# A change to a kernel

A Trainium2 kernel in Tile for eight cores. Each change is traced through the code before it is run; then its result is given, and at the end why.

## The inputs

From the reference program:

~~~python
kernel_name = 'mk_adj_resnorm_d2_adj_256_fabafa'
def setup_float32(seed: int = 0):
    np.random.seed(seed)
    _w = jnp.asarray
    def _rec_inputs():
        import jax
        import jax.numpy as jnp
        _gk = jax.random.key(0)
        x = -0.0002928 + 1 * jax.random.normal(jax.random.fold_in(_gk, 1), (16, 1024, 256), jnp.float32)
        _a = jax.random.bernoulli(jax.random.fold_in(_gk, 2), 0.03125, (1024, 1024))
        _a = jnp.logical_or(_a, jnp.swapaxes(_a, -1, -2))
        _a = jnp.logical_or(_a, jnp.eye(1024, dtype=bool))
        _af = _a.astype(jnp.float32)
        _af = _af * jax.random.uniform(jax.random.fold_in(_gk, 3), (1024, 1024), jnp.float32, 0.05, 5.06092)
        adj = _af
        return x, adj
    x, adj = _rec_inputs()
    def _L0_gnn_setup():
        import jax, jax.numpy as jnp
        import numpy as np
        HEADS = 4
        key = jax.random.key(0)
        k1, k2, k3 = jax.random.split(key, 3)
        B, N, C = (16, 1024, 256)
        x = jax.random.normal(k1, (B, N, C), dtype=jnp.float32)
        para = jnp.ones((1, C, 32, 32), dtype=jnp.float32)
        adj = jax.random.normal(k2, (N, N), dtype=jnp.float32)
        kv_w = jax.random.normal(k3, (C, 2 * C), dtype=jnp.float32) * 0.02
        return {'x': x, 'para': para, 'adj': adj, 'kv_w': kv_w}
    _L0_gnn_all = _L0_gnn_setup()
    _L0_gnn_in = {k: v for k, v in _L0_gnn_all.items() if k in ('para', 'kv_w', )}
    del _L0_gnn_all
    def _L1_gnn_setup():
        import jax, jax.numpy as jnp
        import numpy as np
        EPS = 1e-05
        def _batchnorm(x, gamma, beta):
            mu = jnp.mean(x, axis=0)
            var = jnp.var(x, axis=0)
            return (x - mu) * jax.lax.rsqrt(var + EPS) * gamma + beta
        key = jax.random.key(0)
        ks = jax.random.split(key, 4)
        b, n, d, h, o = (32, 2048, 256, 512, 256)
        features = jax.random.normal(ks[0], (b, n, d), dtype=jnp.float32)
        A = jax.random.uniform(ks[1], (n, n), dtype=jnp.float32)
        lim1 = float(np.sqrt(6.0 / (d + h)))
        W1 = jax.random.uniform(ks[2], (h, d), minval=-lim1, maxval=lim1, dtype=jnp.float32)
        b1 = jnp.zeros((h,), jnp.float32)
        lim2 = float(np.sqrt(6.0 / (h + o)))
        W2 = jax.random.uniform(ks[3], (o, h), minval=-lim2, maxval=lim2, dtype=jnp.float32)
        b2 = jnp.zeros((o,), jnp.float32)
        g1 = jnp.ones((h,), jnp.float32)
        be1 = jnp.zeros((h,), jnp.float32)
        g2 = jnp.ones((o,), jnp.float32)
        be2 = jnp.zeros((o,), jnp.float32)
        return {'features': features, 'A': A, 'W1': W1, 'b1': b1, 'g1': g1, 'be1': be1, 'W2': W2, 'b2': b2, 'g2': g2, 'be2': be2}
    _L1_gnn_all = _L1_gnn_setup()
    _L1_gnn_in = {k: v for k, v in _L1_gnn_all.items() if k in ('W1', 'b1', 'g1', 'be1', 'W2', 'b2', 'g2', 'be2', )}
    del _L1_gnn_all
    return {
        "x": x,
        "adj": adj,
        "L0_gnn_para": _L0_gnn_in["para"],
        "L0_gnn_kv_w": _L0_gnn_in["kv_w"],
        "L1_gnn_W1": _L1_gnn_in["W1"],
        "L1_gnn_b1": _L1_gnn_in["b1"],
        "L1_gnn_g1": _L1_gnn_in["g1"],
        "L1_gnn_be1": _L1_gnn_in["be1"],
        "L1_gnn_W2": _L1_gnn_in["W2"],
        "L1_gnn_b2": _L1_gnn_in["b2"],
        "L1_gnn_g2": _L1_gnn_in["g2"],
        "L1_gnn_be2": _L1_gnn_in["be2"],
    }
def setup_inputs():
    return {k: jnp.asarray(v).astype(jnp.bfloat16) for k, v in setup_float32(0).items()}
~~~

## The kernel

This version passes the check below. Parts that the changes do not touch are left out, as marked.

~~~python
from contextlib import ExitStack
import numpy as np
from concourse import bass, dve_ops, mybir
from concourse.kernels.custom_comms.operand import DstId, remote_transfer
from concourse.libnrt import (
    TRN2_NUM_CORES_PER_NODE,
    PhysicalAddress,
    get_dma_mask_from_physical,
    logical_to_physical_core_id,
)
from concourse.masks import make_identity
NODE = TRN2_NUM_CORES_PER_NODE
BF = mybir.dt.bfloat16
F32 = mybir.dt.float32
ACT = mybir.ActivationFunctionType
ALU = mybir.AluOpType
AX = mybir.AxisListType
B = 2
N = 1024
C = 256
T = 8
H = 4
HD = 64
HID = 512
EPS = 1e-5
FMAX = 3.4028234e38
DEN_LO, DEN_HI = 1e-20, 1e30
SM_SCALE = 1.0 * (1.0 + 1e-6) / (np.sqrt(HD) + 1e-6)
PIECES = (2, 2, 4, 4, 4)
WARM1 = 18
BUDGET, BUDGET1 = 520, 640
FILL = 700
def input_shard_spec():
    return {"x": (("core_a", "core_b", "hbm"), None, None)}
def kernel(tc, ins, outs):
# ... lines 36 to 38 left out
    ET = mybir.EngineType
    with tc.sbuf_pool(name="keep", bufs=1) as keep, ExitStack() as pstack, ExitStack() as astack:
# ... lines 41 to 44 left out
        def misc(shape=(128, 512)):
            if spare:
                return spare["pool"].tile(list(shape), F32, name="bank")
            return psm.tile(list(shape), F32, name="misc")
        def xtile():
            return psx.tile([128, 2, 512], F32, name="X")
        def otile():
            return pso.tile([128, 2, 512], F32, name="O")
        ident = keep.tile([128, 128], BF, name="ident")
        make_identity(nc, ident[:])
        eps_t = keep.tile([128, 1], F32, name="eps_t")
        nc.vector.memset(eps_t[:], EPS)
        x1 = keep.tile([128, B, T, C], BF, name="x1")
        W1T = keep.tile([128, 2, HID], BF, name="W1T")
        W2T = keep.tile([128, 4, C], BF, name="W2T")
        g1 = keep.tile([128, 4], BF, name="g1")
        be1 = keep.tile([128, 4], BF, name="be1")
        g2 = keep.tile([128, 2], BF, name="g2")
        be2 = keep.tile([128, 2], BF, name="be2")
        hraw = keep.tile([128, 4, B, N], BF, name="hraw")
        st1 = keep.tile([128, 4, 5, 3], F32, name="st1")
        nc.gpsimd.memset(st1[:], float(N))
        with tc.sbuf_pool(name="early", bufs=1) as ep, tc.sbuf_pool(name="work", bufs=2) as wp:
            xs = ep.tile([128, B, T, C], BF, name="xs")
            xT = ep.tile([128, B, 2, N], BF, name="xT")
            adj = ep.tile([128, T, N], BF, name="adj")
            AT = ep.tile([128, T, N], BF, name="AT")
            para = ep.tile([128, 2, N], BF, name="para")
            kvw = ep.tile([128, 2, 2 * C], BF, name="kvw")
            kT = ep.tile([128, B, 2, N], BF, name="kT")
            qT = ep.tile([128, B, 2, N], BF, name="qT")
            va = ep.tile([128, B, T, H, HD + 1], BF, name="va")
            att = ep.tile([128, B, T, C], BF, name="att")
            fs = ep.tile([128, B, T, C], BF, name="fs")
            aggT = ep.tile([128, B, 2, N], BF, name="aggT")
            drow = ep.tile([128, N], F32, name="drow")
            rec = ep.tile([128, B, 4, 2, 2, 2], F32, name="rec")
            nrec = B * 4 * 2 * 2 * 2
            okay = ep.tile([128, nrec], F32, name="okay")
            okn = ep.tile([128, 1], F32, name="okn")
            unsafe = ep.tile([1, 1], mybir.dt.int32, name="unsafe")
# ... lines 86 to 106 left out
            invc = ep.tile([128, 128], BF, name="invc")
            nc.vector.memset(invc[:], 1.0 / C)
            onec = ep.tile([128, 1], BF, name="onec")
# ... lines 110 to 112 left out
            mhalf = ep.tile([128, T], F32, name="mhalf")
            nc.vector.memset(mhalf[:], -0.5)
            ones_f = ep.tile([128, 128], F32, name="ones_f")
            nc.gpsimd.memset(ones_f[:], 1.0)
            nc.gpsimd.memset(va[:, :, :, :, HD : HD + 1], 1.0)
            cn = ep.tile([128, B, T], F32, name="cn")
            ncn = ep.tile([128, B, T], F32, name="ncn")
            nc1 = ep.tile([128, T], F32, name="nc1")
            crow, chalf, W = {}, {}, {}
            SLOT1 = (0, 1, 2, 0, 3, 1, 2, 0)
            def utile(t):
                return hraw[:, t % 4, :, :].rearrange("p b n -> p (b n)").bitcast(F32)
            def utile1(t):
                return utile(SLOT1[t])
            def mm(out_ap, lhsT, rhs, start, stop):
                nc.tensor.matmul(out_ap, lhsT=lhsT, rhs=rhs, start=start, stop=stop)
            def rowmean(ps_ap, b, hf):
                for k in range(2):
                    mm(ps_ap, invc[:], xT[:, b, k, hf * 512 : (hf + 1) * 512], k == 0, k == 1)
            def colmean(pc, b, neg):
                for t in range(T):
                    for k in range(2):
                        mm(
                            pc[:, t : t + 1], xT[:, b, k, t * 128 : (t + 1) * 128], invc[:, 0:1],
                            t == 0 and k == 0, t == T - 1 and k == 1,
                        )
                nc.vector.tensor_copy(cn[:, b, :], pc[:, 0:T])
                nc.vector.tensor_scalar(out=ncn[:, b, :], in0=pc[:, 0:T], scalar1=neg, scalar2=None, op0=ALU.mult)
            def q_evac(b, ct, n0, n1, ps_ap):
                nc.vector.custom_op(
                    dve_ops.TENSOR_MUL_SAT, out=qT[:, b, ct, n0:n1], in0=ps_ap, in1=para[:, ct, n0:n1], s0=FMAX, s1=0.0
                )
            def kT_mm(ps_ap, b, hp, n0, n1):
                for k in range(2):
                    mm(ps_ap, kvw[:, k, hp * 128 : (hp + 1) * 128], xT[:, b, k, n0:n1], k == 0, k == 1)
            def v_piece(b, t2):
                ps = misc((128, 2, C))
                for i in range(2):
                    for k in range(2):
                        mm(
                            ps[:, i, :], xT[:, b, k, (2 * t2 + i) * 128 : (2 * t2 + i + 1) * 128],
                            kvw[:, k, C : 2 * C], i == 0 and k == 0, i == 1 and k == 1,
                        )
                evac(va[:, b, 2 * t2 : 2 * t2 + 2, :, 0:HD], ps[:].rearrange("p t (h d) -> p t h d", h=H))
                yield 526
            def kT_piece(b, hp, hf):
                ps = misc()
                kT_mm(ps[:], b, hp, hf * 512, hf * 512 + 512)
                evac(kT[:, b, hp, hf * 512 : hf * 512 + 512], ps[:])
                yield 526
            def u0_abs(t):
                u = utile(t)
                nc.scalar.activation(out=u, in_=crow[0][:], func=ACT.Abs, bias=ncn[:, 0, t : t + 1])
                return u, -1.0, 0.0
            def u0_min(t):
                u = utile(t)
                nc.vector.scalar_tensor_tensor(
                    out=u, in0=crow[0][:], scalar=cn[:, 0, t : t + 1], in1=chalf[0][:], op0=ALU.min, op1=ALU.subtract
                )
                return u, 2.0, ncn[:, 0, t : t + 1]
            def w0_sig(u, sc, bias):
                sg = wp.tile([128, N], BF, name="sg", bufs=4)
                nc.scalar.activation(out=sg[:], in_=u, func=ACT.Sigmoid, scale=sc, bias=bias)
                return sg
            def w0_mult(t, sg, eng):
                W[0, t] = wp.tile([128, N], BF, name="W", bufs=9)
                eng.tensor_tensor(out=W[0, t][:], in0=sg[:], in1=adj[:, t, :], op=ALU.mult)
            U1 = {}
            def u1_tile(t, how):
                u = utile1(t)
                if how == "pool":
                    nc.gpsimd.tensor_scalar(
                        out=u, in0=crow[1][:], scalar1=cn[:, 1, t : t + 1], scalar2=2.0, op0=ALU.min, op1=ALU.mult
                    )
                    nc.gpsimd.tensor_tensor(out=u, in0=u, in1=crow[1][:], op=ALU.subtract)
                    U1[t] = (u, 0.5, ncn[:, 1, t : t + 1])
                else:
                    nc.scalar.activation(out=u, in_=crow[1][:], func=ACT.Abs, bias=nc1[:, t : t + 1])
                    U1[t] = (u, -0.5, 0.0)
            deg = ep.tile([128, T], F32, name="deg")
            dinv = ep.tile([128, T], F32, name="dinv")
            nd = fs[:, 1, 0:4, :].rearrange("p t (a c) -> p (t a) c", a=2)
            ddm = aggT[:, 1, :, :].rearrange("p d n -> p (d n)").bitcast(F32).rearrange("p (t c) -> p t c", t=T)
            noti = ep.tile([128, 128], BF, name="noti")
            nc.gpsimd.tensor_scalar(out=noti[:], in0=ident[:], scalar1=-1.0, scalar2=1.0, op0=ALU.mult, op1=ALU.add)
            def diag_blocks():
                for t in range(T):
                    blk = AT[:, t, t * 128 : (t + 1) * 128]
                    nc.gpsimd.tensor_tensor(out=nd[:, t, :], in0=blk, in1=noti[:], op=ALU.mult)
                for t in range(T):
                    blk = AT[:, t, t * 128 : (t + 1) * 128]
                    nc.gpsimd.tensor_tensor(out=blk, in0=blk, in1=ident[:], op=ALU.add)
            def degrees():
                pd = misc()
                for t in range(T):
                    for k in range(T):
                        mm(pd[:, t : t + 1], adj[:, k, t * 128 : (t + 1) * 128], onec[:], t == 0 and k == 0, False)
                    for k in range(T):
                        src = nd[:, t, :] if k == t else AT[:, k, t * 128 : (t + 1) * 128]
                        mm(pd[:, t : t + 1], src, onec[:], False, t == T - 1 and k == T - 1)
                    yield 460
                nc.vector.tensor_scalar(out=deg[:], in0=pd[:, 0:T], scalar1=1.0, scalar2=None, op0=ALU.add)
                nc.gpsimd.tensor_tensor(out=dinv[:], in0=deg[:], in1=mhalf[:], op=ALU.pow)
                fill.extend([(0, None)] * 3 + [(1600, dinv_diagonals)])
            def dinv_diagonals():
                for t in range(T):
                    nc.vector.tensor_scalar(
                        out=ddm[:, t, :], in0=ident[:], scalar1=dinv[:, t : t + 1], scalar2=None, op0=ALU.mult
                    )
                dd_done.append(1)
            dd_done = []
            def drow_piece(hf):
                pr = misc()
                for i in range(4):
                    mm(pr[:, i * 128 : (i + 1) * 128], ones_f[:], ddm[:, 4 * hf + i, :], i == 0, i == 3)
                    if i % 2:
                        yield 500
                sl = slice(hf * 512, (hf + 1) * 512)
                nc.vector.tensor_copy(drow[:, sl], pr[:])
            def g1_piece(ct, hf):
                ps = misc()
                sl = slice(hf * 512, (hf + 1) * 512)
                for t in range(T):
                    mm(ps[:], xs[:, 1, t, ct * 128 : (ct + 1) * 128], W[1, t][:, sl], t == 0, t == T - 1)
                    if t % 2 == 1:
                        yield 526
                q_evac(1, ct, hf * 512, hf * 512 + 512, ps[:])
            def agg_mm(ps_ap, b, dt, nh, m0, m1):
                for mt in range(m0, m1):
                    mm(
                        ps_ap, fs[:, b, mt, dt * 128 : (dt + 1) * 128], AT[:, mt, nh * 512 : (nh + 1) * 512],
                        mt == 0, mt == T - 1,
                    )
            def agg_evac(b, dt, nh, ps_ap):
                sl = slice(nh * 512, (nh + 1) * 512)
                nc.vector.tensor_tensor(out=aggT[:, b, dt, sl], in0=ps_ap, in1=drow[:, sl], op=ALU.mult)
            def agg_piece(b, dt, nh):
                ps = misc()
                for m in range(0, T, 2):
                    agg_mm(ps[:], b, dt, nh, m, m + 2)
                    yield 526
                agg_evac(b, dt, nh, ps[:])
            def h_mm(ps_ap, b, ht, nh):
                for k in range(2):
                    mm(ps_ap, W1T[:, k, ht * 128 : (ht + 1) * 128], aggT[:, b, k, nh * 512 : (nh + 1) * 512], k == 0, k == 1)
            def h_piece(b, ht, nh):
                ps = misc()
                h_mm(ps[:], b, ht, nh)
                sl = slice(nh * 512, (nh + 1) * 512)
                evac(hraw[:, ht, b, sl], ps[:])
                yield 526
            hsum = ep.tile([128, 2, 4], F32, name="hsum")
            def h0_sums():
                for ht in range(4):
                    src = hraw[:, ht, 0, :]
                    for i, func in enumerate((ACT.Copy, ACT.Square)):
                        junk = wp.tile([128, N], BF, name="W", bufs=9)
                        nc.scalar.activation(out=junk[:], in_=src, func=func, accum_out=hsum[:, i, ht : ht + 1])
            def h0_stats():
                nc.vector.tensor_scalar(out=st1[:, :, 0, 1], in0=hsum[:, 0, :], scalar1=1.0 / N, scalar2=None, op0=ALU.mult)
                nc.vector.tensor_tensor(out=hsum[:, 0, :], in0=hsum[:, 0, :], in1=st1[:, :, 0, 1], op=ALU.mult)
                nc.vector.tensor_tensor(out=st1[:, :, 0, 2], in0=hsum[:, 1, :], in1=hsum[:, 0, :], op=ALU.subtract)
            def h1_stats(ht, nh, ps):
                nc.vector.bn_stats(st1[:, ht, 1 + 2 * nh : 3 + 2 * nh, :].rearrange("p a k -> p (a k)"), ps)
            def h_last(b, ht, nh):
                ps = bank()
                h_mm(ps[:], b, ht, nh)
                if b == 1:
                    h1_stats(ht, nh, ps[:])
                nc.scalar.copy(out=hraw[:, ht, b, nh * 512 : (nh + 1) * 512], in_=ps[:])
            def ln1_stats(b, nq):
                ts2 = slice(nq * 2, nq * 2 + 2)
                nc.vector.tensor_tensor(out=att[:, b, ts2, :], in0=att[:, b, ts2, :], in1=xs[:, b, ts2, :], op=ALU.add)
                s6 = wp.tile([128, 2, 6], F32, name="s6")
                mv = wp.tile([128, 2, 2], F32, name="mv")
                for i in range(2):
                    nc.vector.bn_stats(s6[:, i, :], att[:, b, nq * 2 + i, :])
                for i in range(2):
                    nc.vector.bn_aggr(mv[:, i, :], s6[:, i, :])
                return mv
            def ln1_apply(b, nq, dst, mv, sc, eng):
                for i in range(2):
                    t = nq * 2 + i
                    eng.tensor_scalar(
                        out=dst[:, b, t, :], in0=att[:, b, t, :], scalar1=mv[:, i, 0:1], scalar2=sc[:, i : i + 1],
                        op0=ALU.subtract, op1=ALU.mult,
                    )
            def ln1(b, nq):
                cell = {}
                def stats():
                    mv = cell["mv"] = ln1_stats(b, nq)
                    ve = wp.tile([128, 2], F32, name="ve")
                    nc.gpsimd.tensor_scalar(out=ve[:], in0=mv[:, :, 1], scalar1=EPS, scalar2=None, op0=ALU.add)
                    rs = cell["rs"] = wp.tile([128, 2], F32, name="rs")
                    nc.gpsimd.tensor_tensor(out=rs[:], in0=ve[:], in1=mhalf[:, 0:2], op=ALU.pow)
                    rd = cell["rd"] = wp.tile([128, 2], F32, name="rd")
                    nc.gpsimd.tensor_tensor(out=rd[:], in0=rs[:], in1=dinv[:, nq * 2 : nq * 2 + 2], op=ALU.mult)
                def apply():
                    ln1_apply(b, nq, fs, cell["mv"], cell["rd"], nc.vector)
                    ln1_apply(b, nq, x1, cell["mv"], cell["rs"], nc.gpsimd)
                return [(1250, stats), (0, None), (0, None), (520, apply)]
            def ln1_last(b, nq):
                mv = ln1_stats(b, nq)
                rs = wp.tile([128, 2], F32, name="rs")
                nc.scalar.activation(out=rs[:], in_=mv[:, :, 1], func=ACT.Sqrt, bias=eps_t[:, 0:1])
                nc.vector.reciprocal(rs[:], rs[:])
                rd = wp.tile([128, 2], F32, name="rd")
                nc.vector.tensor_tensor(out=rd[:], in0=rs[:], in1=dinv[:, nq * 2 : nq * 2 + 2], op=ALU.mult)
                ln1_apply(b, nq, fs, mv, rd, nc.vector)
                ln1_apply(b, nq, x1, mv, rs, nc.gpsimd)
            def check_sums():
                rv = rec[:].rearrange("p b q h j t -> p (b q h j t)")
                nc.vector.tensor_scalar(out=okay[:], in0=rv, scalar1=1.0 / DEN_HI, scalar2=None, op0=ALU.is_ge)
                nc.vector.scalar_tensor_tensor(
                    out=okay[:], in0=rv, scalar=1.0 / DEN_LO, in1=okay[:], op0=ALU.is_le, op1=ALU.mult
                )
                nc.vector.reduce_sum(out=okn[:], in_=okay[:], axis=AX.X)
            def check_total():
                ps = bank()
                mm(ps[0:1, 0:1], ones_f[:, 0:1], okn[:], True, True)
                nc.vector.tensor_scalar(
                    out=unsafe[:], in0=ps[0:1, 0:1], scalar1=-1.0, scalar2=float(128 * nrec), op0=ALU.mult, op1=ALU.add
                )
            def redo_with_max():
# ... lines 337 to 349 left out
            def redo_rows(b, t):
                scale = SM_SCALE * (2.0 if b == 0 else 1.0)
                qt = wp.tile([128, 2, 128], BF, name="qt")
                nc.vector.tensor_copy(qt[:], qT[:, b, :, bass.ds(t * 128, 128)])
                for h in range(H):
                    hp, j = h // 2, h % 2
                    pj = slice(j * 64, (j + 1) * 64)
                    mx = wp.tile([128, 2], F32, name="mx")
                    sh = wp.tile([128, 1], F32, name="sh")
                    halves = [bank() for _ in range(2)]
                    P = wp.tile([128, N], BF, name="sg", bufs=4)
                    for hf in range(2):
                        mm(
                            halves[hf][:], qt[pj, hp, :],
                            kT[pj, b, hp, hf * 512 : (hf + 1) * 512], True, True,
                        )
                        nc.vector.reduce_max(out=mx[:, hf : hf + 1], in_=halves[hf][:], axis=AX.X)
                    nc.vector.reduce_max(out=sh[:], in_=mx[:], axis=AX.X)
                    nc.vector.tensor_scalar(out=sh[:], in0=sh[:], scalar1=-scale, scalar2=None, op0=ALU.mult)
                    for hf in range(2):
                        nc.scalar.activation(
# ... lines 371 to 373 left out
                    PT = wp.tile([128, N], BF, name="sg", bufs=4)
                    for hf in range(2):
                        pt = bank()
                        for i in range(4):
                            m = hf * 4 + i
                            mm(pt[:, i * 128 : (i + 1) * 128], P[:, m * 128 : (m + 1) * 128], ident[:], i == 0, i == 3)
                        nc.vector.tensor_copy(PT[:, hf * 512 : (hf + 1) * 512], pt[:])
                    o = bank()
                    for m in range(T):
                        mm(o[:, 0 : HD + 1], PT[:, m * 128 : (m + 1) * 128], va[:, b, m, h, :], m == 0, m == T - 1)
                    nc.vector.reciprocal(mx[:, 0:1], o[:, HD : HD + 1])
                    nc.vector.scalar_tensor_tensor(
                        out=att[:, b, bass.ds(t, 1), h * HD : (h + 1) * HD].rearrange("p a d -> p (a d)"),
                        in0=o[:, 0:HD], scalar=mx[:, 0:1],
                        in1=xs[:, b, bass.ds(t, 1), h * HD : (h + 1) * HD].rearrange("p a d -> p (a d)"),
                        op0=ALU.mult, op1=ALU.add,
                    )
                row = att[:, b, bass.ds(t, 1), :].rearrange("p a c -> p (a c)")
                s6 = wp.tile([128, 2, 6], F32, name="s6")
                mv = wp.tile([128, 2, 2], F32, name="mv")
                rs = wp.tile([128, 2], F32, name="rs")
# ... lines 395 to 397 left out
                nc.vector.reciprocal(rs[:, 0:1], rs[:, 0:1])
                nc.vector.tensor_tensor(out=rs[:, 1:2], in0=rs[:, 0:1], in1=dinv[:, bass.ds(t, 1)], op=ALU.mult)
                for dst, i in ((x1, 0), (fs, 1)):
                    nc.vector.tensor_scalar(
                        out=dst[:, b, bass.ds(t, 1), :].rearrange("p a c -> p (a c)"), in0=row, scalar1=mv[:, 0, 0:1],
                        scalar2=rs[:, i : i + 1], op0=ALU.subtract, op1=ALU.mult,
                    )
            groups = [(b, 2 * h2 + i, hp) for b in range(B) for h2 in range(2) for hp in range(2) for i in range(2)]
            units = [g + (mp,) for g in groups for mp in range(4)]
            NU = len(units)
            Xs, Ps, Os = {}, {}, {}
            def S(u):
                b, nq, hp, mp = units[u]
                Xs[u] = xtile()
                for i in range(2):
                    mt = 2 * mp + i
                    for j in range(2):
                        pj = slice(j * 64, (j + 1) * 64)
                        mm(
                            Xs[u][:, j, i * 256 : (i + 1) * 256], kT[pj, b, hp, mt * 128 : (mt + 1) * 128],
                            qT[pj, b, hp, nq * 256 : (nq + 1) * 256], True, True,
                        )
            def EXP(u):
                Ps[u] = wp.tile([128, 2, 512], BF, name="P", bufs=6)
                nc.scalar.activation(
                    out=Ps[u][:], in_=Xs.pop(u)[:], func=ACT.Exp, scale=SM_SCALE * (2.0 if units[u][0] == 0 else 1.0)
                )
            def PV(u):
                b, nq, hp, mp = units[u]
                if (b, nq, hp, mp) == (0, 0, 0, 0) or (b == 1 and mp == 0):
                    Os[0] = otile()
                o, P = Os[0], Ps.pop(u)
                w_ = 4 * (HD + 1)
                r = rec[:, b, nq, hp, :, :]
                to = att[:, b, nq * 2 : nq * 2 + 2, hp * 128 : (hp + 1) * 128].rearrange("p t (j d) -> p j t d", j=2)
                if b == 0:
                    bank_ = (u // 4) % 2
                    for i in range(2):
                        for j in range(2):
                            for nt in range(2):
                                c0_ = (2 * j + nt) * (HD + 1)
                                mm(
                                    o[:, bank_, c0_ : c0_ + HD + 1], P[:, j, i * 256 + nt * 128 : i * 256 + (nt + 1) * 128],
                                    va[:, b, 2 * mp + i, 2 * hp + j, :],
# ... lines 442 to 444 left out
                else:
                    for i in range(2):
                        for j in range(2):
                            for nt in range(2):
                                for half in range(2):
                                    pj = slice(half * 64, (half + 1) * 64)
                                    c0_ = (2 * j + nt) * (HD + 1)
                                    mm(
                                        o[:, half, c0_ : c0_ + HD + 1],
                                        P[pj, j, i * 256 + nt * 128 : i * 256 + (nt + 1) * 128],
# ... lines 455 to 458 left out
                if mp == 3:
                    if b == 1:
                        ob = wp.tile([128, w_], F32, name="ob")
                        nc.vector.tensor_copy(ob[:], o[:, 1, 0:w_])
                        os_ = wp.tile([128, 2, 2, HD + 1], F32, name="os")
# ... lines 464 to 468 left out
                    nc.vector.tensor_tensor(
                        out=to, in0=sums[:, :, :, 0:HD], in1=r.unsqueeze(3).broadcast_to([128, 2, 2, HD]), op=ALU.mult
                    )
                    if hp == 1 and (b, nq) != (1, 3):
                        fill.extend(ln1(b, nq))
            ORDER0 = (0, 2, 1, 3, 5, 4, 6, 7)
            if True:
                nc.scalar.activation(out=nc1[:, 0:1], in_=eps_t[:], func=ACT.Sigmoid)
                wps = otile()
                cps = misc()
                for i in range(8):
                    mm(wps[:, 0, :], warm[:, 0:128], warm, i == 0, i == 7)
                colmean(cps, 0, -1.0)
                c0, k0 = xtile(), xtile()
                for hf in range(2):
                    rowmean(c0[:, hf, :], 0, hf)
                crow[0] = wp.tile([128, N], F32, name="crow", bufs=1)
                chalf[0] = wp.tile([128, N], F32, name="chalf", bufs=1)
                nc.scalar.copy(out=crow[0][:], in_=c0[:].rearrange("p h n -> p (h n)"))
                for hf in range(2):
                    kT_mm(k0[:, hf, :], 0, 0, hf * 512, hf * 512 + 512)
                wps = otile()
                for i in range(10):
                    mm(wps[:, 0, :], warm[:, 0:128], warm, i == 0, i == 9)
                u, sg = {}, {}
                u[0] = u0_abs(0)
                nc.vector.tensor_copy(kT[:, 0, 0, :], k0[:].rearrange("p h n -> p (h n)"))
                nc.vector.tensor_scalar(out=chalf[0][:], in0=crow[0][:], scalar1=0.5, scalar2=None, op0=ALU.mult)
                u[1] = u0_min(1)
                sg[0] = w0_sig(*u[0])
                sg[1] = w0_sig(*u[1])
                u[2] = u0_min(2)
                w0_mult(0, sg[0], nc.vector)
                w0_mult(1, sg[1], nc.gpsimd)
                sg[2] = w0_sig(*u[2])
                u[3] = u0_abs(3)
                u[4] = u0_min(4)
                w0_mult(2, sg[2], nc.vector)
                sg[3] = w0_sig(*u[3])
                sg[4] = w0_sig(*u[4])
                u[5] = u0_min(5)
                w0_mult(3, sg[3], nc.vector)
                w0_mult(4, sg[4], nc.gpsimd)
                sg[5] = w0_sig(*u[5])
                u[6] = u0_abs(6)
                u[7] = u0_min(7)
                w0_mult(5, sg[5], nc.vector)
                sg[6] = w0_sig(*u[6])
                sg[7] = w0_sig(*u[7])
                w0_mult(6, sg[6], nc.vector)
                w0_mult(7, sg[7], nc.vector)
                ga = xtile()
                gb = [misc() for _ in range(2)]
                acc = [[ga[:, 0, :], ga[:, 1, :]], [gb[0][:], gb[1][:]]]
                for i, t in enumerate(ORDER0):
                    for ct in range(2):
                        for hf in range(2):
                            mm(
                                acc[ct][hf], xs[:, 0, t, ct * 128 : (ct + 1) * 128],
                                W[0, t][:, hf * 512 : (hf + 1) * 512], i == 0, i == T - 1,
                            )
                q_evac(0, 0, 0, 512, acc[0][0])
                q_evac(0, 0, 512, 1024, acc[0][1])
                S(0)
                S(1)
                q_evac(0, 1, 512, 1024, acc[1][1])
                evac_on_act = False
                def evac(out_ap, ps):
                    def on_act():
                        nc.scalar.copy(out=out_ap, in_=ps)
                    if evac_on_act and not act_jobs:
                        act_jobs.append(on_act)
                    else:
                        nc.vector.tensor_copy(out_ap, ps)
                def flush_act():
                    for j in act_jobs:
                        j()
                    act_jobs.clear()
                fill, act_jobs = [], []
                bg = []
                def mean1():
                    pc = misc()
                    colmean(pc, 1, -0.5)
                    nc.vector.tensor_scalar(out=nc1[:], in0=cn[:, 1, :], scalar1=-1.0, scalar2=None, op0=ALU.mult)
                    yield 400
                    crow[1] = wp.tile([128, N], F32, name="crow", bufs=1)
                    chalf[1] = wp.tile([128, N], F32, name="chalf", bufs=1)
                    for hf in range(2):
                        pc = misc()
                        sl = slice(hf * 512, hf * 512 + 512)
                        for k in range(2):
                            mm(pc[:], invc[:], xT[:, 1, k, sl], k == 0, k == 1)
                        nc.vector.tensor_copy(crow[1][:, sl], pc[:])
                        yield 526
                    nc.vector.tensor_scalar(out=chalf[1][:], in0=crow[1][:], scalar1=0.5, scalar2=None, op0=ALU.mult)
                for t2 in range(4):
                    if t2 == 2:
                        bg.append((0, 0, mean1()))
                    bg.append((0, 2 * (t2 // 2), v_piece(0, t2)))
                for hf in range(2):
                    bg.append((0, 4, kT_piece(0, 1, hf)))
                bg.append((4, 8, degrees()))
                for hf in range(2):
                    bg.append((0, 22, kT_piece(1, 0, hf)))
                for hf in range(2):
                    bg.append((14, 24, drow_piece(hf), lambda: dd_done))
                for t2 in range(4):
                    bg.append((10, 26, v_piece(1, t2)))
                for hf in range(2):
                    bg.append((20, 28 + 16 * hf, g1_piece(0, hf), lambda: len(w1_done) == T))
                    if hf == 0:
                        for h2 in range(2):
                            bg.append((20, 36, kT_piece(1, 1, h2)))
                    bg.append((20, 36 + 16 * hf, g1_piece(1, hf), lambda: len(w1_done) == T))
                for nh in range(2):
                    for dt in range(2):
                        bg.append((38, NU, agg_piece(0, dt, nh)))
                for nh in range(2):
                    for ht in range(4):
                        bg.append((38, NU, h_piece(0, ht, nh)))
                budget = 0.0
                def pull(u, add):
                    nonlocal budget
                    budget = min(budget + add, 1500)
                    while bg and (bg[0][1] <= u or (budget > 0 and bg[0][0] <= u)):
                        if len(bg[0]) > 3 and not bg[0][3]():
                            if bg[0][1] > u:
                                break
                            while not bg[0][3]():
                                f = fill.pop(0)[1]
                                if f:
                                    f()
                        try:
                            budget -= next(bg[0][2])
                        except StopIteration:
                            bg.pop(0)
                fbudget = 0.0
                def refill(add):
                    nonlocal fbudget
                    fbudget = min(fbudget + add, 2000)
                    while fill and fbudget > 0:
                        cost, f = fill.pop(0)
                        if f is None:
                            break
                        f()
                        fbudget -= cost
                def u1_half(t, hf):
                    sl = slice(hf * 512, (hf + 1) * 512)
                    if hf == 0:
                        U1[t] = (utile1(t), 1.0, ncn[:, 1, t : t + 1])
                    nc.vector.scalar_tensor_tensor(
                        out=U1[t][0][:, sl], in0=crow[1][:, sl], scalar=cn[:, 1, t : t + 1], in1=chalf[1][:, sl],
                        op0=ALU.min, op1=ALU.subtract,
                    )
                    if hf == 1:
                        u1_done.add(t)
                def tanh1(t):
                    uu, sc, bias = U1[t]
                    TH[t] = wp.tile([128, N], F32, name="th")
                    nc.scalar.activation(out=TH[t][:], in_=uu, func=ACT.Tanh, scale=sc, bias=bias)
                    fill[:0] = [(660, lambda hf=hf: w1_half(t, hf)) for hf in range(2)]
                def w1_half(t, hf):
                    sl = slice(hf * 512, (hf + 1) * 512)
                    if hf == 0:
                        W[1, t] = wp.tile([128, N], BF, name="W", bufs=9)
                    nc.vector.scalar_tensor_tensor(
                        out=W[1, t][:, sl], in0=TH[t][:, sl], scalar=1.0, in1=adj[:, t, sl], op0=ALU.add, op1=ALU.mult
                    )
                    if hf == 1:
                        w1_done.add(t)
                TH, w1_done, u1_done = {}, set(), set()
                how1 = ("dve", "dve", "pool", "dve", "pool", "act", "pool", "dve")
                when1 = {6: 0, 8: 1, 10: 3, 12: 5, 14: 7, 16: 2, 18: 4, 22: 6}
                diag_blocks()
                for u in range(0, NU + 2, 2):
                    if u == NU:
                        break
                    if u in (2, 6, 18):
                        u1_tile({2: 2, 6: 4, 18: 6}[u], "pool")
                    t = when1.get(u + 4)
                    if t is not None and how1[t] == "dve":
                        fill[:0] = [(660, lambda t=t, hf=hf: u1_half(t, hf)) for hf in range(2)]
                    if u < NU:
                        EXP(u)
                    if u in when1:
                        t = when1[u]
                        if how1[t] == "act":
                            u1_tile(t, "act")
                        while not (how1[t] != "dve" or t in u1_done) or len(TH) - len(w1_done) > 1:
                            f = fill.pop(0)[1]
                            if f:
                                f()
                        tanh1(t)
                    flush_act()
                    if u + 2 < NU:
                        S(u + 2)
                    if u >= 2:
                        PV(u - 1)
                    evac_on_act = u >= 28
                    refill(2 * FILL)
                    pull(u, 2 * BUDGET if u < 28 else 2 * BUDGET1)
                    if u < NU:
                        EXP(u + 1)
                    if u + 3 < NU:
                        S(u + 3)
                    if u < NU:
                        PV(u)
                    if u == 0:
                        q_evac(0, 1, 0, 512, acc[1][0])
                flush_act()
                for _, f in fill:
                    if f:
                        f()
                PV(NU - 1)
                astack.close()
                ps8 = pstack.enter_context(tc.psum_pool(name="ps8", bufs=8, reuse_waits="tile"))
                def bank(shape=(128, 512)):
                    return ps8.tile(list(shape), F32, name="bank")
                spare["pool"] = ps8
                for i, e in enumerate(bg):
                    for _ in e[2]:
                        pass
                    for j in act_jobs:
                        j()
                    act_jobs.clear()
                    if i == 2:
                        ln1_last(1, 3)
                        check_sums()
                def keep_warm(n):
                    ps = bank()
                    for i in range(n):
                        mm(ps[:], ident[:], adj[:, 0, 0:512], i == 0, i == n - 1)
                ag = {(dt, nh): bank() for nh in range(2) for dt in range(2)}
                for mt in range(6):
                    for nh in range(2):
                        for dt in range(2):
                            agg_mm(ag[dt, nh][:], 1, dt, nh, mt, mt + 1)
                if len(bg) < 3:
                    ln1_last(1, 3)
                    check_sums()
# ... lines 709 to 726 left out
        def exchange(st, nt, name):
            trip = keep.tile([128, nt, 3], F32, name=f"trip{name}")
# ... lines 729 to 731 left out
            slots = keep.tile([128, 8, nt, 3], F32, name=f"slots{name}")
# ... lines 733 to 738 left out
            gm = keep.tile([128, nt, 2], F32, name=f"gm{name}")
# ... lines 740 to 742 left out
        def scale_shift(gm, g, be, nt, name):
            sd = keep.tile([128, nt], F32, name=f"sd{name}")
            nc.scalar.activation(out=sd[:], in_=gm[:, :, 1], func=ACT.Sqrt, bias=eps_t[:, 0:1])
            nc.vector.reciprocal(sd[:], sd[:])
            s = keep.tile([128, nt], F32, name=f"s{name}")
            tn = keep.tile([128, nt], F32, name=f"t{name}")
            nc.vector.tensor_tensor(out=s[:], in0=sd[:], in1=g[:], op=ALU.mult)
            nc.vector.tensor_tensor(out=tn[:], in0=gm[:, :, 0], in1=s[:], op=ALU.mult)
            nc.vector.tensor_tensor(out=tn[:], in0=tn[:], in1=be[:], op=ALU.subtract)
            return s, tn
        gm1 = exchange(st1[:], 4, "a")
        s1, tn1 = scale_shift(gm1, g1, be1, 4, "a")
        with tc.sbuf_pool(name="late", bufs=1) as lp, tc.sbuf_pool(name="lw", bufs=4) as lw:
            npc = len(PIECES)
            off = [sum(PIECES[:i]) for i in range(npc)]
            near = [lp.tile([128, 3, PIECES[i], C], BF, name=f"near{i}") for i in range(npc)]
            far = [lp.tile([128, 4, PIECES[i], C], BF, name=f"far{i}") for i in range(npc)]
            hr = lp.tile([128, 4, B, N], BF, name="hr")
            oraw = lp.tile([128, 2, B * N], BF, name="oraw")
            yT = lp.tile([128, 2, B * N], BF, name="yT")
            fin = [lp.tile([128, PIECES[i], C], BF, name=f"fin{i}") for i in range(npc)]
            st2 = lp.tile([128, 2, 4, 6], F32, name="st2")
            hv = hraw[:].rearrange("p h b n -> p h (b n)")
            hrv = hr[:].rearrange("p h b n -> p h (b n)")
            t1 = keep.tile([128, 4], F32, name="t1")
            nc.vector.tensor_scalar(out=t1[:], in0=tn1[:], scalar1=-1.0, scalar2=None, op0=ALU.mult)
            def relu_chunk(ch):
                sl = slice(ch * 512, (ch + 1) * 512)
                for ht in range(4):
                    if ht == 3:
                        nc.scalar.activation(
                            out=hrv[:, ht, sl], in_=hv[:, ht, sl], func=ACT.Relu, scale=s1[:, ht : ht + 1],
                            bias=t1[:, ht : ht + 1],
                        )
                    else:
                        nc.vector.tensor_scalar(
                            out=hrv[:, ht, sl], in0=hv[:, ht, sl], scalar1=s1[:, ht : ht + 1],
                            scalar2=tn1[:, ht : ht + 1], op0=ALU.mult, op1=ALU.max,
                        )
            relu_chunk(0)
            for ch in range(4):
                sl = slice(ch * 512, (ch + 1) * 512)
                if ch < 3:
                    relu_chunk(ch + 1)
                for ot in range(2):
                    ps = bank()
                    for k in range(4):
                        nc.tensor.matmul(
                            ps[:], lhsT=W2T[:, k, ot * 128 : (ot + 1) * 128], rhs=hrv[:, k, sl],
                            start=(k == 0), stop=(k == 3),
                        )
                    nc.vector.bn_stats(st2[:, ot, ch, :], ps[:])
                    nc.scalar.copy(out=oraw[:, ot, sl], in_=ps[:])
            x1v = x1[:].rearrange("p b t c -> p (b t) c")
            pairs, cell = {}, {}
# ... lines 798 to 807 left out
            ) as cc:
                with tc.manual_schedule(engines={ET.PE, ET.Activation, ET.DVE}):
                    def y_part(k0, k1, ot):
                        sl = slice(k0 * 256, k1 * 256)
                        nc.vector.tensor_scalar(
                            out=yT[:, ot, sl], in0=oraw[:, ot, sl], scalar1=s2[:, ot : ot + 1],
                            scalar2=tn2[:, ot : ot + 1], op0=ALU.mult, op1=ALU.subtract,
                        )
                    def y_rows(k):
                        for i in range(2):
                            for ot in range(2):
                                nc.tensor.matmul(
                                    pairs[k][:, i, ot * 128 : (ot + 1) * 128],
                                    lhsT=yT[:, ot, (2 * k + i) * 128 : (2 * k + i + 1) * 128], rhs=ident[:], start=False,
                                    stop=(i == 1 and ot == 1),
                                )
                    def stats(k):
                        s6 = lw.tile([128, 2, 6], F32, name="s6l")
                        mv = lw.tile([128, 2, 2], F32, name="mvl")
                        sd = lw.tile([128, 2], F32, name="sdl")
                        for i in range(2):
                            nc.vector.bn_stats(s6[:, i, :], pairs[k][:, i, :])
                        for i in range(2):
                            nc.vector.bn_aggr(mv[:, i, :], s6[:, i, :])
                        nc.scalar.activation(out=sd[:], in_=mv[:, :, 1], func=ACT.Sqrt, bias=eps_t[:, 0:1])
                        cell[k] = mv, sd
                    def apply(k):
                        mv, sd = cell[k]
                        pc = max(i for i in range(npc) if off[i] <= 2 * k)
                        fo = fin[pc][:, 2 * k - off[pc] : 2 * k - off[pc] + 2, :]
                        nm = lw.tile([128, 2], F32, name="nml")
                        nc.vector.reciprocal(sd[:], sd[:])
                        nc.vector.scalar_tensor_tensor(
                            out=nm[:], in0=mv[:, :, 0], scalar=-1.0, in1=sd[:], op0=ALU.mult, op1=ALU.mult
                        )
                        for i in range(2):
# ... lines 844 to 884 left out
            def put(i, ranks):
                for r in ranks:
                    src = fin[i][:] if r == 0 else near[i][:, r - 1, :, :] if r < 4 else far[i][:, r - 4, :, :]
                    nc.sync.dma_start(out=ov[:, r, off[i] : off[i] + PIECES[i], :], in_=src)
# ... lines 889 to 899 left out
def recv_total(arm, ranks):
    lg0 = arm.logical % NODE - arm.logical % 8
    dst = logical_to_physical_core_id(lg0, arm.node_id_4, trn_type="TRN2")
    total = 0
    for r in ranks:
        src = logical_to_physical_core_id(lg0 + r, arm.node_id_4, trn_type="TRN2")
        total += bin(get_dma_mask_from_physical(src, dst)).count("1")
    return total
~~~

## The check

Each version is built for the chip and then run in the instruction-level simulator with its race detector on. The run must end, and the outputs must be finite and agree with the reference within bounds. A version can fail by a data race, a semaphore race, a deadlock, NaN or inf, wrong values, a read of memory that it has not written, or a refusal by the build. The simulator fills memory that was never written with NaN and refuses most reads of bytes that still belong to an earlier tile. Tile gives a tile its slot at its first write; tiles of one tag take their slots in the order in which the code first writes them, while other ready work may be reordered; a deadlock over slots is found when the kernel is built.

## Change 1, to the kernel above

~~~diff
--- before.py
+++ after.py
@@ -532,6 +532,15 @@
                 S(0)
                 S(1)
                 q_evac(0, 1, 512, 1024, acc[1][1])
+                pc = otile()[:, 0, 0:T]
+                colmean(pc, 1, -0.5)
+                nc.vector.tensor_scalar(out=nc1[:], in0=cn[:, 1, :], scalar1=-1.0, scalar2=None, op0=ALU.mult)
+                c1 = otile()
+                crow[1] = wp.tile([128, N], F32, name="crow1", bufs=1)
+                chalf[1] = wp.tile([128, N], F32, name="chalf", bufs=1)
+                for hf in range(2):
+                    rowmean(c1[:, hf, :], 1, hf)
+                nc.scalar.copy(out=crow[1][:], in_=c1[:].rearrange("p h n -> p (h n)"))
                 evac_on_act = False
                 def evac(out_ap, ps):
                     def on_act():
@@ -546,25 +555,9 @@
                     act_jobs.clear()
                 fill, act_jobs = [], []
                 bg = []
-                def mean1():
-                    pc = misc()
-                    colmean(pc, 1, -0.5)
-                    nc.vector.tensor_scalar(out=nc1[:], in0=cn[:, 1, :], scalar1=-1.0, scalar2=None, op0=ALU.mult)
-                    yield 400
-                    crow[1] = wp.tile([128, N], F32, name="crow", bufs=1)
-                    chalf[1] = wp.tile([128, N], F32, name="chalf", bufs=1)
-                    for hf in range(2):
-                        pc = misc()
-                        sl = slice(hf * 512, hf * 512 + 512)
-                        for k in range(2):
-                            mm(pc[:], invc[:], xT[:, 1, k, sl], k == 0, k == 1)
-                        nc.vector.tensor_copy(crow[1][:, sl], pc[:])
-                        yield 526
-                    nc.vector.tensor_scalar(out=chalf[1][:], in0=crow[1][:], scalar1=0.5, scalar2=None, op0=ALU.mult)
                 for t2 in range(4):
                     if t2 == 2:
-                        bg.append((0, 0, mean1()))
-                    bg.append((0, 2 * (t2 // 2), v_piece(0, t2)))
+                            bg.append((0, 2 * (t2 // 2), v_piece(0, t2)))
                 for hf in range(2):
                     bg.append((0, 4, kT_piece(0, 1, hf)))
                 bg.append((4, 8, degrees()))
@@ -638,13 +631,14 @@
                         w1_done.add(t)
                 TH, w1_done, u1_done = {}, set(), set()
                 how1 = ("dve", "dve", "pool", "dve", "pool", "act", "pool", "dve")
-                when1 = {6: 0, 8: 1, 10: 3, 12: 5, 14: 7, 16: 2, 18: 4, 22: 6}
+                when1 = {6: 0, 8: 1, 10: 3, 12: 7, 14: 2, 16: 4, 20: 6}
+                u1_tile(5, "act")
+                tanh1(5)
+                nc.vector.tensor_scalar(out=chalf[1][:], in0=crow[1][:], scalar1=0.5, scalar2=None, op0=ALU.mult)
                 diag_blocks()
                 for u in range(0, NU + 2, 2):
                     if u == NU:
                         break
-                    if u in (2, 6, 18):
-                        u1_tile({2: 2, 6: 4, 18: 6}[u], "pool")
                     t = when1.get(u + 4)
                     if t is not None and how1[t] == "dve":
                         fill[:0] = [(660, lambda t=t, hf=hf: u1_half(t, hf)) for hf in range(2)]
@@ -659,6 +653,8 @@
                             if f:
                                 f()
                         tanh1(t)
+                    if u in (2, 6, 14):
+                        u1_tile({2: 2, 6: 4, 14: 6}[u], "pool")
                     flush_act()
                     if u + 2 < NU:
                         S(u + 2)
~~~

### Trace

1. The diff, hunk by hunk.
 - Hunk 1: after `q_evac(0, 1, 512, 1024, acc[1][1])` it adds `pc = otile()[:, 0, 0:T]`, `colmean(pc, 1, -0.5)`, the `nc1` write, `c1 = otile()`, `crow[1]` under the new name "crow1" (4096 bytes a partition), `chalf[1]`, `rowmean` and a ScalarE copy.
 - Hunk 2: it removes `mean1` and its entry, and moves the `bg.append` of `v_piece(0, t2)` to a deeper indent, below `if t2 == 2:`.
 - Hunk 3: it alters `when1`, issues `u1_tile(5, "act")`, `tanh1(5)` and the `chalf[1]` write before the loop, and drops the early "pool" call.
 - Hunk 4: it puts the "pool" call behind `tanh1(t)`, at u in (2, 6, 14).

2. Hunk 1, PSUM. `otile()` gives [128, 2, 512] F32, 4096 bytes, two banks. `pc` is one bank of it, 8 columns. `colmean` starts with `t == 0 and k == 0` only and closes at t=7, k=1, so one flag clears the bank and later columns find clear bits and overwrite, as the Trainium skill's PSUM page describes for groups on disjoint columns. `rowmean` gives each half its own bank, with start at k=0 for each. Each O tile has its readers issued before the next: `cn` and `ncn` read `pc`, the copy reads `c1`, then `PV(0)` calls `otile()`. No cycle arises there.

3. Hunk 1, operands. The added copy reads PSUM on ScalarE and writes fp32 SBUF, which is legal. `cn[:, 1, :]` is written inside `colmean` before `nc1` reads it. `crow[1]` has its own name, so it does not wait for readers of `crow[0]`. `chalf[1]` shares tag "chalf" with `chalf[0]`, whose readers `u0_min` are all issued before. Its first write is the `tensor_scalar` in hunk 3, and its first reader is `u1_half`, issued later. Names and order close this.

4. Space: growth is one 4096-byte tile. The total is not formed here.

5. Hunk 2, by hand. After the change the loop is `for t2 in range(4):`, `if t2 == 2:`, and then the append inside it. t2=0: condition false, nothing appended. t2=1: nothing. t2=2: `(0, 2, v_piece(0, 2))` appended. t2=3: nothing. In the earlier code the append stood at loop level and ran four times. The question is who now writes `va[:, 0, ...]` for the other token tiles.

6. Writers of `va` in the printed lines: `nc.gpsimd.memset(va[:, :, :, :, HD : HD + 1], 1.0)`, which covers column 64 only, and `evac(va[:, b, 2 * t2 : 2 * t2 + 2, :, 0:HD], ...)` in `v_piece`. With b=0 only t2=2 is left, so token tiles 4 and 5 are written. Tiles 0, 1, 2, 3, 6 and 7 of batch 0 keep columns 0 to 63 unwritten. For b=1, `bg.append((10, 26, v_piece(1, t2)))` is still in a full loop, so those are written. The left-out setup lines 86 to 106 stand before `v_piece` is defined; the printed code computes this product only there.

7. Readers. Units run with `groups` first entry (0, 0, 0), so units[0] = (0, 0, 0, 0). At u=0 the loop calls `PV(0)`; its matmuls take `va[:, b, 2 * mp + i, 2 * hp + j, :]`, with mp=0, i=0, j=0: `va[:, 0, 0, 0, :]`, 65 columns. Columns 0 to 63 were never written, and column 64 holds 1.0. At u=2, mp=1 and 2 come in: `PV(1)` reads tiles 2 and 3, unwritten, and `PV(2)` reads tiles 4 and 5, written. `PV(3)` reads 6 and 7, unwritten. The matmul's operand is the raw memory, which the simulator holds as NaN. No schedule can change this, since no writer exists.

8. Could the earlier pass rely on other tiles in those bytes? `va` is one `ep` tile with bufs=1, first written by the memset, and before `PV(0)` nothing else names those bytes under another tile. The read is of never-written data. If the simulator let it through, NaN would run into `o`, `att` and `fs`.

9. Hunk 3, slots. SLOT1 = (0, 1, 2, 0, 3, 1, 2, 0), so t=5 and t=1 share slot 1. `tanh1(5)` is issued before the loop, and `u1_half(1)` is queued at u=4, so the order holds. `fill`, `TH`, `W` and `U1` exist before `tanh1(5)`. Tag "th" has 2 slots, and the test `len(TH) - len(w1_done) > 1` drains before a third.

10. Hunk 3, slot 0: t=0, 3 and 7. `when1` has 10: 3 and 12: 7. t=7's halves are queued when u+4 = 12, so at u=8, and put at the front of `fill`. `tanh1(3)` is issued at u=10. At u=8 `tanh1(1)` puts two 660-cost entries in front; `refill(1400)` spends 1320 and has budget left for `u1_half(7, 0)` when the carry is not negative enough to stop it. That would overwrite half of slot 0 before `tanh1(3)` reads it, if t=3 was already written in the refill at u=6. In the passing code t=7 was queued at u=10, with its refill behind `tanh1(3)`. This is a possible finite error in W[1, 3], and it comes after step 7's read.

11. Hunk 4: t=2 and t=6 share slot 2. `tanh1(2)` is at u=14 and the pool write of t=6 follows in the same trip, so Tile orders write after read. t=4, slot 3, is written at u=6 and read at u=16. These close by issue order.

12. Misc slots: at u=0 the pull takes `v_piece(0, 2)` and a kT piece, less work than before, with `gb` still waiting for the `q_evac` behind `PV(0)`. No new wait is added.

13. Weighing: the missing three `v_piece(0, t2)` entries are certain on every schedule and are met at `PV(0)`. The slot-0 overwrite in step 10 is later and only gives wrong values. The forecast is a refusal for a read of never-written memory in `va`; NaN reported downstream would be the other face of the same fault.

Verdict before the run: it reads memory that it has not written, or goes out of bounds (chance of passing: 2 in 100).

### Result

The version read memory that it had not written, or went out of bounds.

~~~text
concourse.bass_interp.WorkerFailure: Worker process crashed during simulation: 1 (exit code 1), 2 (exit code 1), 3 (exit code 1), 4 (exit code 1), 5 (exit code 1), 6 (exit code 1), 7 (exit code 1), 8 (exit code 1)
Worker 1 raised RuntimeError: Attempt to read data for sbuf tensor va_137 (id: 25) accessed memory that's partially uninitialized
(The other workers' errors are in this exception's `raised`, and on stderr.)
~~~

## Trying a fix

Steps 5 to 7 found it: worker 1's `va_137` is `va`, partially uninitialized because `if t2 == 2:` admits only `v_piece(0, 2)`. Append all four pieces again. Step 10's overwrite of slot 0 is cured too, by giving t=7 slot 1.

~~~diff
--- before.py
+++ after.py
@@ -120,5 +120,5 @@
             nc1 = ep.tile([128, T], F32, name="nc1")
             crow, chalf, W = {}, {}, {}
-            SLOT1 = (0, 1, 2, 0, 3, 1, 2, 0)
+            SLOT1 = (0, 1, 2, 0, 3, 1, 2, 1)
             def utile(t):
                 return hraw[:, t % 4, :, :].rearrange("p b n -> p (b n)").bitcast(F32)
@@ -557,6 +557,5 @@
                 bg = []
                 for t2 in range(4):
-                    if t2 == 2:
-                            bg.append((0, 2 * (t2 // 2), v_piece(0, t2)))
+                    bg.append((0, 2 * (t2 // 2), v_piece(0, t2)))
                 for hf in range(2):
                     bg.append((0, 4, kT_piece(0, 1, hf)))
~~~

Deadlines 0, 0, 2, 2 write each `va` pair before its `PV`. `refill` stands at -340 after u=6, so the drain at u=10 runs `u1_half(7)` before `u1_half(3, 1)`; in slot 0 that corrupts t=3. Slot 1 is free after `tanh1(1)` at u=8. No tile is added. The remaining risk is a wait over PSUM slots with the three restored pieces, which the first version already issued; it weighs little. Chance of passing: 87 in 100.

The patched version passed the check.

The run confirms that the patched version, not run on a chip, passes. Restoring the append cures the fault and gives up nothing of the change. The `SLOT1` edit adds no tile: t=1 is read at u=8, before t=7's first write at u=10. No run tested that edit alone, so the pass does not prove it was needed; the order of calls supports it.

## Why change 1 failed

The rule that unwritten memory may as a rule not be read comes from the check; the missing writer comes from the code. Before the change the append stood at loop level, so every token tile of batch 0 had its writer before its `PV`. On a chip the matmuls would multiply whatever bytes lay in SBUF, so batch 0's attention would be wrong there too (not run).

The trace in hindsight. The forecast was right. Steps 5 to 7 decided it. Step 10's doubt is sound, though the overwrite does not come by the path it names. By the printed budgets the refill at u=6 runs `u1_half(3, 0)`, leaves `u1_half(3, 1)` and carries -340, so the refill at u=8 stops at -260 before t=7's halves. What step 10 missed is the drain loop ahead of `tanh1(3)` at u=10: t=3 is not yet in `u1_done`, so it pops both halves of t=7 and then `u1_half(3, 1)`. With the failing version's `SLOT1`, `tanh1(3)` would find t=7's values in the first half of slot 0, and `tanh1(7)` t=3's in the second, so W[1, 7] is exposed as well as W[1, 3]. The patched version keeps that order of calls but gives t=7 slot 1, so the two no longer share bytes. No printed run shows whether the overwrite would have exceeded the bounds of the check.

To carry over. When a block inside a loop is deleted, check the indent of the statement that followed it and count how many times it still runs, then match each slice it wrote against the readers.
